# A change to a kernel

A Trainium2 kernel in raw Bass. Each change is traced through the code before it is run; then its result is given, and at the end why.

## The inputs

From the reference program:

~~~python
kernel_name = 'mk_adaln_ffn_d2_seqx_r8_b5ac9a'
~~~

The reference program's inputs, by name, type and shape:

~~~text
x: float32 [32, 32, 256]
itok_B_0_7: int32 [32]
fside_8xS_0: float32 [8, 32]
itok_B_1_198: int32 [32]
L0_cond_weights: float32 [8, 32, 32]
L0_ffn_w1: float32 [1024, 256]
L0_ffn_b1: float32 [1024]
L0_ffn_w2: float32 [256, 1024]
L0_ffn_b2: float32 [256]
L1_cond_weights: float32 [200, 32, 32]
L1_ffn_wa: float32 [256, 16]
L1_ffn_rg: float32 [16, 256, 128]
L1_ffn_rgb: float32 [16, 128]
L1_ffn_rw1: float32 [16, 256, 128]
L1_ffn_rb1: float32 [16, 128]
L1_ffn_rw2: float32 [16, 128, 256]
L1_ffn_rb2: float32 [16, 256]
L1_ffn_sg: float32 [2, 256, 128]
L1_ffn_sgb: float32 [2, 128]
L1_ffn_sw1: float32 [2, 256, 128]
L1_ffn_sb1: float32 [2, 128]
L1_ffn_sw2: float32 [2, 128, 256]
L1_ffn_sb2: float32 [2, 256]
~~~

## The kernel

This version passes the check below. Parts that the changes do not touch are left out, as marked.

~~~python
import numpy as np
import concourse.bass as bass
from concourse import mybir
from contextlib import ExitStack
P = 128
B, C, D = 32, 32, 256
NT = B * C // P
BT = P // C
KD = D // P
F1 = 1024
KF = F1 // P
E, SH, TOPK = 16, 2, 2
F = 128
N0, N1 = 8, 200
EPS_RMS, EPS_Q, QMAX = 1e-6, 1e-5, 127.0
MAGIC = 1.5 * 2.0 ** 23
GROUPS = (0, 3), (3, 6), (6, 8)
HALF = NT // 2
NW = B * C * TOPK // P
NP = NW + E - 1
NPX = NP + 1
LAG_SUM = 1
POOL_SUMS = (0, 3, 5)
RING = 4
AHEAD = 6
FIRST_LOADS = 2
TURN = 20
HIDS, QBUF = 3, 2
PICKED = 2
WCOLS = 3 * D
DO = 2 * D
GB, UB = DO, DO + 1
def gate_at(k):
    return 2 * F * k
def up_at(k):
    return 2 * F * k + F
def adaln_moe(nc, x, idx, idxrow, table0, tab0, table1, w1t, b1, w2t, b2, wa, wshared, bshared, wfirst, wlast, bdown, out):
    f32, bf16, i32, u32 = mybir.dt.float32, mybir.dt.bfloat16, mybir.dt.int32, mybir.dt.uint32
    ALU, ACT, AX = mybir.AluOpType, mybir.ActivationFunctionType, mybir.AxisListType
    ctx = ExitStack()
    with ctx:
        def sb(name, shape, dt=f32):
            return ctx.enter_context(nc.sbuf_tensor(name, shape, dt))
        def ps(name, shape, dt=f32):
            return ctx.enter_context(nc.psum_tensor(name, shape, dt))
        def sem(name):
            return ctx.enter_context(nc.semaphore(name))
        def sems(name, n):
            return [sem(f"{name}{i}") for i in range(n)]
        y_rows = nc.dram_tensor("y_rows", [NT * P, D], f32).ap()
        token_out = nc.dram_tensor("token_out", [NT * P * TOPK, D], f32).ap()
        idx_sb = sb("idx_sb", [P, NT], i32)
        idx_row = sb("idx_row", [1, 2, B], i32)
        idxf = sb("idxf", [P, NT])
        sidx = sb("sidx", [P, N0])
        tab0_sb = sb("tab0_sb", [P, C + 1, N0])
# ... lines 57 to 64 left out
        y_sb = sb("y_sb", [P, NT, D])
        yT_sb = sb("yT_sb", [P, KD, NT, P])
        raw = sb("raw", [P, 2 * KD * F1])
        w1_sb = raw[:, 0:KD * F1].rearrange("p (k o) -> p k o", k=KD)
        w2_sb = raw[:, KD * F1:].rearrange("p (k o) -> p k o", k=KF)
        xrT = raw[:, :].rearrange("p (w k n) -> p w k n", w=NW, k=KD)
        w1s = sb("w1s", [P, KD, F1], bf16)
        w2s = sb("w2s", [P, KF, D], bf16)
        wabs = sb("wabs", [P, 2])
        wmean = sb("wmean", [P, 2])
        b1_sb = sb("b1_sb", [P, F1])
        b2_sb = sb("b2_sb", [P, D])
        wa_sb = sb("wa_sb", [P, KD, E])
        bdr = sb("bdr", [P, D])
        ones_f = sb("ones_f", [P, P])
        ones_b = sb("ones_b", [P, P], bf16)
        zeros_b = sb("zeros_b", [P, NT * E], bf16)
        before_b = sb("before_b", [P, P], bf16)
        ident_f = sb("ident_f", [P, P])
        h0 = sb("h0", [P, NT, D])
        st = [sb(f"stats{n}", [P, 8, NT]) for n in range(2)]
        halfneg = sb("halfneg", [P, NT])
        wnow = sb("wnow", [P, AHEAD, DO + 2])
        wdown = sb("wdown", [P, E, D])
        picked = wdown[:, :, :].rearrange("p (g k) n -> p g (k n)", k=TOPK)
        stage = sb("stage", [P, (HIDS + 2) * F1 + F1 // 2])
        hid = stage[:, 0:HIDS * F1].rearrange("p (g n) -> p g n", n=F1)
        pre = stage[:, HIDS * F1:(HIDS + 2) * F1].rearrange("p (g n) -> p g n", n=F1)
        warm = sb("warm", [P, 2])
        junk = stage[:, (HIDS + 2) * F1:(HIDS + 2) * F1 + F1 // 2].bitcast(bf16)
        rq0 = sb("rq0", [P, 2, D])
        qT0 = sb("qT0", [P, 2, KD, P], bf16)
        qT1 = sb("qT1", [P, QBUF, KF, P], bf16)
        aff = sb("aff", [P, NT, E])
        top = sb("top", [P, NT, 8])
        topi = sb("topi", [P, NT, 8], u32)
        topf = sb("topf", [P, NT, TOPK])
        prob = sb("prob", [P, NT, TOPK])
# ... lines 103 to 108 left out
        after = sb("after", [E, 1])
# ... lines 110 to 125 left out
        named_f = sb("named_f", [P, NW])
        dest = sb("dest", [P, NW], i32)
        token = sb("token", [P, NW], i32)
        wtf = sb("wtf", [P, NPX])
        pair_e = sb("pair_e", [P, NPX], i32)
        pair_w = sb("pair_w", [P, NPX], i32)
        edge = sb("edge", [P, NPX])
        at_row = sb("at_row", [P, NPX])
# ... lines 134 to 137 left out
        combined = sb("combined", [P, NT, E + SH])
        combT = sb("combT", [P, NT * P])
        rr = sb("rr", [P, NW, D])
        wsh = sb("wsh", [P, SH, WCOLS])
        bsh = sb("bsh", [P, 2, SH])
        base = x1_sb
        shy = stage[:, HIDS * F1:(HIDS + 2) * F1].rearrange("p (e n) -> p e n", e=SH)
        shg = stage[:, 2 * F1:3 * F1].rearrange("p (b n) -> p b n", b=2)
        xr = stage[:, 0:RING * D].rearrange("p (s n) -> p s n", s=RING)
        gl = stage[:, F1:F1 + 2 * F].rearrange("p (b n) -> p b n", b=2)
        gT = stage[:, F1 + 2 * F:F1 + 5 * F].rearrange("p (b n) -> p b n", b=3)
        hits = yT_sb[:, :, :, :].rearrange("p k g n -> p (k g n)")[:, 0:PICKED * C * N0].rearrange("p (b c s) -> p b c s", b=PICKED, s=N0)
        sides = yT_sb[:, KD - 1, NT - 1, 0:NT * N0].rearrange("p (g s) -> p g s", s=N0)
        res = h0
        SS, AMAX, VAR, RINV, LIM, SCALE, DEQ = range(7)
        S = [ps(f"S{i}", [P, 512]) for i in range(2)]
        T = [ps(f"T{i}", [P, 512]) for i in range(2)]
        M = [ps(f"M{i}", [P, 1024]) for i in range(2)]
        Q = M[1][:, :].rearrange("p (k m) -> p k m", m=P)
        def T_f(i, n):
            return T[i][:, 0:n * P].rearrange("p (k m) -> p k m", m=P)
        def group(names):
            return (sem(n) for n in names.split())
        d_idx, d_tab, d_w1, d_w2, d_b, d_bx, d_wa, d_wsh, d_bias = group("d_idx d_tab d_w1 d_w2 d_b d_bx d_wa d_wsh d_bias")
        d_row, d_y, d_down, d_sent, d_out = group("d_row d_y d_down d_sent d_out")
        d_x, d_blk0, d_blk1 = sems("d_x", 2), sems("d_blk0_", NT), sems("d_blk1_", NT)
        d_now, d_xr = sems("d_now", AHEAD), sems("d_xr", RING)
        d_pick = sems("d_pick", NT)
        p_const, p_pow, p_zero, p_xb, p_own, p_sum, p_rq0, p_rq1, p_past, p_named, p_pad = group(
            "p_const p_pow p_zero p_xb p_own p_sum p_rq0 p_rq1 p_past p_named p_pad")
        v_own, v_empty, v_same, v_side, v_blk0, v_mean, v_abs, v_var, v_scale0, v_scale1, v_take = group(
            "v_own v_empty v_same v_side v_blk0 v_mean v_abs v_var v_scale0 v_scale1 v_take")
        v_pre, v_max1, v_x1, v_chosen, v_prob, v_count, v_col, v_row, v_token, v_pair, v_pairs, v_mask, v_comb = group(
            "v_pre v_max1 v_x1 v_chosen v_prob v_count v_col v_row v_token v_pair v_pairs v_mask v_comb")
        v_shy, v_base, v_g, v_acc = group("v_shy v_base v_g v_acc")
        v_res = sems("v_res", NT)
        a_sign, a_h0, a_sq0, a_gelu, a_sq1, a_q1, a_y, a_yT, a_aff, a_shg, a_gl, a_xrT, a_scaled, a_ends, a_sig, a_comb = group(
            "a_sign a_h0 a_sq0 a_gelu a_sq1 a_q1 a_y a_yT a_aff a_shg a_gl a_xrT a_scaled a_ends a_sig a_comb")
        t_mean, t_c0, t_turn0, t_turn1, t_turny, t_mm1, t_mm2, t_c1, t_logit, t_count, t_place, t_ends, t_named, t_pairs = group(
            "t_mean t_c0 t_turn0 t_turn1 t_turny t_mm1 t_mm2 t_c1 t_logit t_count t_place t_ends t_named t_pairs")
        t_sg, t_su, t_base, t_xr, t_gate, t_up, t_dn, t_comb = group("t_sg t_su t_base t_xr t_gate t_up t_dn t_comb")
        P_MASK, P_FRONT, P_ALL = 2, 4, 17
        def group_of(g):
            return next(q for q, (c, end) in enumerate(GROUPS) if g < end)
        def tile_at(i, lag):
            return i - lag if 0 <= i - lag < NT else None
        STEPS = range(NT)
        LOGITS = {5: 0, 6: 1, 7: 2}
        FRONT_H0, FRONT_SCALE = {0: 2, 1: 3}, {0: 2, 2: 3}
        POWS = {(0, 0): 1, (0, 1): 2}
        VARS = {(0, 0): 1, (0, 1): 2}
        for i in STEPS:
            if i % 2:
                VARS[1, i // 2] = len(VARS) + 1
            if i in FRONT_SCALE:
                VARS[0, FRONT_SCALE[i]] = len(VARS) + 1
        for i in STEPS:
            if i % 2:
                POWS[1, i // 2] = len(POWS) + 1
            if i in FRONT_SCALE:
                POWS[0, FRONT_SCALE[i]] = len(POWS) + 1
        def logit_bank(q):
            return M[0][:, 0:512] if q == 1 else T[0][:, :]
        LAST = 2 * SH - 1
        def shared_gates(n):
            return S[1][:, :] if n % 2 else M[0][:, 0:512]
        def shared_ups(n):
            return T[0][:, :] if n == LAST else T[1][:, :] if n % 2 else M[0][:, 512:1024]
        def base_bank(g):
            return (M[0][:, 0:D], M[0][:, 512:512 + D], M[1][:, 0:D], M[1][:, 512:512 + D],
                    T[0][:, 0:D], T[1][:, 0:D], S[1][:, 0:D], S[0][:, 0:D])[g]
        def fetch(eng, g):
            eng.dma_start(picked[:, g, :], token_out[g * P * TOPK:(g + 1) * P * TOPK, :].rearrange("(p k) d -> p (k d)", k=TOPK)
                          ).then_inc(d_pick[g], 16)
        block = ctx.enter_context(nc.Block())
        @block.sync
        def _(sp):
# ... lines 215 to 218 left out
            def blocks(layer, blk, table, last, g, landed):
                whose = nc.values_load_multi_w_load_instructions(
                    idx_row[0:1, layer, g * BT:(g + 2) * BT], engines=[mybir.EngineType.SP], min_val=0, max_val=last,
                    skip_runtime_bounds_check_because="the conditions name rows of the table")[1]
                for n in range(2 * BT):
                    c = slice(n % BT * C, (n % BT + 1) * C)
                    sp.dma_start(blk[c, g + n // BT, c], table[bass.ds(whose[n], 1), :, :].rearrange("a c d -> (a c) d")
                                 ).then_inc(landed[g + n // BT], 16)
# ... lines 227 to 244 left out
            for t in range(NP):
                if t % 8 == 0:
                    experts = nc.values_load_multi_w_load_instructions(
                        pair_e[0:1, t:min(t + 8, NP)], engines=[mybir.EngineType.SP], min_val=0, max_val=E - 1,
                        skip_runtime_bounds_check_because="the pairs name each expert at least once, in order")[1]
                if t == FIRST_LOADS:
# ... lines 251 to 263 left out
        def _(pool):
            nc.gpsimd.iota(sidx[:, :], [[1, N0]], base=0, channel_multiplier=0,
                           allow_small_or_imprecise_dtypes=True).then_inc(p_const, 1)
            nc.gpsimd.memset(blk0[:, PICKED:, :], 0.0).then_inc(p_zero, 1)
            own = 0
            def made(ins):
                nonlocal own
                own += 1
                ins.then_inc(p_own, 1)
                pool.wait_ge(p_own, own)
            made(nc.gpsimd.memset(blkmask[:, :], 1.0))
            made(nc.gpsimd.affine_select(out=blkmask[:, :], in_=blkmask[:, :], pattern=[[-C, BT]], compare_op=ALU.is_ge,
                                         fill=0.0, base=0, channel_multiplier=1))
            nc.gpsimd.affine_select(out=blkmask[:, :], in_=blkmask[:, :], pattern=[[C, BT]], compare_op=ALU.is_ge,
                                    fill=0.0, base=C - 1, channel_multiplier=-1).then_inc(p_const, 1)
            made(nc.gpsimd.memset(ident_f[:, :], 0.0))
            nc.gpsimd.affine_select(out=ident_f[:, :], in_=ident_f[:, :], pattern=[[-1, P]], compare_op=ALU.not_equal,
                                    fill=1.0, base=0, channel_multiplier=1).then_inc(p_const, 1)
            nc.gpsimd.memset(halfneg[:, :], -0.5).then_inc(p_const, 1)
            nc.gpsimd.memset(blk1[:, :, :], 0.0).then_inc(p_zero, 1)
            def pair(p):
                return slice(2 * p, 2 * p + 2)
            def inverse_root(layer, p):
                pool.wait_ge(v_var, VARS[layer, p])
                nc.gpsimd.tensor_tensor(st[layer][:, RINV, pair(p)], st[layer][:, VAR, pair(p)], halfneg[:, pair(p)], ALU.pow).then_inc(p_pow, 1)
            def biased_rows(g):
                pool.wait_ge(d_bx, 16)
                pool.wait_ge(d_x[g // HALF], 16)
                nc.gpsimd.tensor_tensor(base[:, g, :], x_sb[:, g, :], b2_sb[:, :], ALU.add).then_inc(p_xb, 1)
            def quantised0(g):
                pool.wait_ge(v_scale0, g // 2 + 1)
                if g >= 2:
                    pool.wait_ge(t_turn0, g - 1)
                nc.gpsimd.tensor_scalar(rq0[:, g % 2, :], h0[:, g, :], st[0][:, SCALE, g:g + 1], MAGIC, ALU.mult, ALU.add).then_inc(p_rq0, 1)
            def quantised1(g):
                pool.wait_ge(v_scale1, g + 1)
                pool.wait_ge(a_sq1, g + 1)
                nc.gpsimd.tensor_scalar(hid[:, g % HIDS, :], hid[:, g % HIDS, :], st[1][:, SCALE, g:g + 1], MAGIC, ALU.mult, ALU.add
                                        ).then_inc(p_rq1, 1)
            pool.wait_ge(p_const, P_FRONT)
            made(nc.gpsimd.memset(before_b[:, :], 0.0))
            nc.gpsimd.affine_select(out=before_b[:, :], in_=before_b[:, :], pattern=[[-1, P]], compare_op=ALU.is_ge,
                                    fill=1.0, base=0, channel_multiplier=1).then_inc(p_const, 1)
            nc.gpsimd.memset(combined[:, :, E:E + SH], 1.0).then_inc(p_const, 1)
            nc.gpsimd.memset(zeros_b[:, :], 0.0).then_inc(p_const, 1)
            made(nc.gpsimd.memset(cntb[:, :], 1.0))
            made(nc.gpsimd.memset(lows[:, :], 0.5 - P / 2))
            made(nc.gpsimd.memset(lows[0:E, :], 0.0))
            nc.gpsimd.affine_select(out=lows[0:E, :], in_=lows[0:E, :], pattern=[[-1, E]], compare_op=ALU.is_ge,
                                    fill=1.0, base=0, channel_multiplier=1).then_inc(p_const, 1)
            made(nc.gpsimd.memset(lowi[:, :], 0.0))
            nc.gpsimd.affine_select(out=lowi[:, :], in_=lowi[:, :], pattern=[[-1, E]], compare_op=ALU.is_ge,
                                    fill=1.0, base=-1, channel_multiplier=1).then_inc(p_const, 1)
            nc.gpsimd.iota(eidx[:, :], [[1, E]], base=0, channel_multiplier=0,
                           allow_small_or_imprecise_dtypes=True).then_inc(p_const, 1)
            nc.gpsimd.iota(tidx[:, :], [[1, NPX]], base=0, channel_multiplier=0,
                           allow_small_or_imprecise_dtypes=True).then_inc(p_const, 1)
            nc.gpsimd.iota(after[:, :], [[0, 1]], base=1, channel_multiplier=1,
                           allow_small_or_imprecise_dtypes=True).then_inc(p_const, 1)
            nc.gpsimd.iota(part[:, :], [[0, 1]], base=0, channel_multiplier=1,
                           allow_small_or_imprecise_dtypes=True).then_inc(p_const, 1)
            nc.gpsimd.iota(iota_s[:, :], [[1, P]], base=0, channel_multiplier=0,
                           allow_small_or_imprecise_dtypes=True).then_inc(p_const, 1)
            nc.gpsimd.iota(iota_w[:, :], [[-P, NW]], base=0, channel_multiplier=0,
                           allow_small_or_imprecise_dtypes=True).then_inc(p_const, 1)
            nc.gpsimd.iota(value[:, 0, :], [[TOPK * P, NT], [0, TOPK]], base=0, channel_multiplier=0,
                           allow_small_or_imprecise_dtypes=True).then_inc(p_const, 1)
            nc.gpsimd.iota(value[:, 1, :], [[0, NT], [1, TOPK]], base=0, channel_multiplier=TOPK,
                           allow_small_or_imprecise_dtypes=True).then_inc(p_const, 1)
            for pad in (bdr, combT):
                nc.gpsimd.memset(pad[:, :], 0.0).then_inc(p_pad, 1)
# ... lines 335 to 351 left out
            def sum_rows(g):
                pool.wait_ge(a_y, g + 1)
                nc.gpsimd.tensor_tensor(base[:, g, :], x1_sb[:, g, :], y_sb[:, g, :], ALU.add).then_inc(p_sum, 1)
            for g in range(NT - 2):
                sum_rows(g)
            pool.wait_ge(a_ends, 1)
            made(nc.gpsimd.tensor_scalar(ends[:, 1:2], ends[:, 0:1], 0.5 - P / 2, 1.0 / P, ALU.add, ALU.mult))
            made(nc.gpsimd.tensor_scalar(ends[:, 2:3], ends[:, 1:2], MAGIC, None, ALU.add))
            made(nc.gpsimd.tensor_scalar(ends[:, 3:4], ends[:, 2:3], -MAGIC, float(NW - 1), ALU.add, ALU.min))
            nc.gpsimd.tensor_scalar(past[:, :], tidx[0:E, :], ends[:, 3:4], after[:, :], ALU.subtract, ALU.is_ge).then_inc(p_past, 1)
            pool.wait_ge(v_col, 1)
            for n in range(2):
                nc.gpsimd.tensor_tensor(named[:, :, n, :], incol[:, :, :], value[:, n, :].unsqueeze(2).to_broadcast([P, NT * TOPK, NW]),
                                        ALU.mult).then_inc(p_named, 1)
            pool.wait_ge(v_token, 1)
            pool.wait_ge(d_y, 16 * NT)
            pool.wait_ge(t_turn1, NT)
            for w in range(NW):
                if w >= RING:
                    pool.wait_ge(t_xr, w - RING + 1)
                nc.gpsimd.indirect_dma_start(xr[:, w % RING, :], None, y_rows,
                                             bass.IndirectOffsetOnAxis(ap=token[:, w:w + 1], axis=0)).then_inc(d_xr[w % RING], 16)
            for g in range(NT - 2, NT):
                sum_rows(g)
            for w in range(NW):
                pool.wait_ge(v_acc, w + E)
                nc.gpsimd.indirect_dma_start(token_out, bass.IndirectOffsetOnAxis(ap=dest[:, w:w + 1], axis=0),
                                             rr[:, w, :], None).then_inc(d_sent, 16)
            for n, g in enumerate(POOL_SUMS):
                pool.wait_ge(v_base, g + 1)
                pool.wait_ge(a_scaled, n + 1)
                made(nc.gpsimd.tensor_tensor(base[:, g, :], base[:, g, :], picked[:, g, 0:D], ALU.add))
                nc.gpsimd.tensor_tensor(res[:, g, :], base[:, g, :], picked[:, g, D:2 * D], ALU.add).then_inc(v_res[g], 1)
        @block.scalar
        def _(act):
# ... lines 387 to 392 left out
            def rows0(p):
                act.wait_ge(v_side, 1)
                for g in (2 * p, 2 * p + 1):
                    act.wait_ge(t_c0, g + 1)
                    nc.scalar.activation(h0[:, g, :], S[g % 2][:, 0:D], ACT.Identity, bias=side0[:, g:g + 1]).then_inc(a_h0, 1)
                for g in (2 * p, 2 * p + 1):
                    act.wait_ge(a_h0, g + 1)
                    nc.scalar.activation(junk[:, 0:D], h0[:, g, :], ACT.Square, accum_out=st[0][:, SS, g:g + 1]).then_inc(a_sq0, 1)
                    act.wait_ge(a_sq0, g + 1)
            def shared_gate(n):
                act.wait_ge(d_wsh, 16 * (SH + 1))
                act.wait_ge(t_sg, n + 1)
                if n >= 2:
                    act.wait_ge(v_shy, n - 1)
                nc.scalar.activation(shg[:, n % 2, :], shared_gates(n), ACT.Gelu, bias=bsh[:, 0, n % SH:n % SH + 1]).then_inc(a_shg, 1)
            act.wait_ge(v_empty, 1)
            nc.scalar.activation(warm[:, 0:1], ones_f[:, 0:1], ACT.Gelu)
            rows0(0)
            act.wait_ge(d_w1, 16)
            nc.scalar.activation(w1s[:, :, :], w1_sb, ACT.Sign).then_inc(a_sign, 1)
            act.wait_ge(d_w2, 16)
            nc.scalar.activation(w2s[:, :, :], w2_sb, ACT.Sign).then_inc(a_sign, 1)
            rows0(1)
            def rows_out(g):
                act.wait_ge(t_c1, g + 1)
                nc.scalar.activation(y_sb[:, g, :], S[1][:, 0:D], ACT.Copy).then_inc(a_y, 1)
            def quantised(g):
                act.wait_ge(t_turn1, g + 1)
                if g >= QBUF:
                    act.wait_ge(t_mm2, g - QBUF + 1)
                nc.scalar.activation(qT1[:, g % QBUF, :, :], Q, ACT.Copy, bias=-MAGIC).then_inc(a_q1, 1)
            def out_turned(g):
                act.wait_ge(t_turny, g + 1)
                nc.scalar.activation(yT_sb[:, :, g, :], T_f(1, KD), ACT.Copy).then_inc(a_yT, 1)
            def affinity(q):
                n = len(range(*GROUPS[q]))
                act.wait_ge(t_logit, GROUPS[q][1])
                nc.scalar.activation(aff[:, slice(*GROUPS[q]), :], logit_bank(q)[:, 0:n * E].rearrange("p (g e) -> p g e", e=E),
                                     ACT.Copy).then_inc(a_aff, 1)
            for i in STEPS:
                act.wait_ge(v_pre, i + 1)
                if i >= HIDS:
                    act.wait_ge(t_turn1, i - HIDS + 1)
                nc.scalar.activation(hid[:, i % HIDS, :], pre[:, i % 2, :], ACT.Gelu).then_inc(a_gelu, 1)
                act.wait_ge(a_gelu, i + 1)
                nc.scalar.activation(junk[:, :], hid[:, i % HIDS, :], ACT.Square, accum_out=st[1][:, SS, i:i + 1]).then_inc(a_sq1, 1)
                act.wait_ge(a_sq1, i + 1)
                if i >= 3:
                    rows_out(i - 3)
# ... lines 442 to 458 left out
            act.wait_ge(t_ends, 1)
            nc.scalar.activation(ends[:, 0:1], M[1][0:E, 768:769], ACT.Copy).then_inc(a_ends, 1)
            act.wait_ge(v_chosen, len(GROUPS))
            nc.scalar.activation(sig[:, :, :], top[:, :, 0:TOPK], ACT.Sigmoid).then_inc(a_sig, 1)
# ... lines 463 to 466 left out
            def rows_turned(w):
                act.wait_ge(t_xr, w + 1)
                nc.scalar.activation(xrT[:, w, :, :], T_f(w % 2, KD), ACT.Copy).then_inc(a_xrT, 1)
            def gate(t):
                act.wait_ge(d_now[t % AHEAD], 16 * (t // AHEAD + 1))
                act.wait_ge(t_gate, t + 1)
                if t >= 2:
                    act.wait_ge(v_g, t - 1)
                nc.scalar.activation(gl[:, t % 2, :], M[1 - t % 2][:, 0:P], ACT.Gelu, bias=wnow[:, t % AHEAD, GB:GB + 1]).then_inc(a_gl, 1)
            def combined_turned():
                for h in range(2):
                    act.wait_ge(p_pad, 2)
                    act.wait_ge(t_comb, h + 1)
                    nc.scalar.activation(combT[0:E + SH, h * 4 * P:(h + 1) * 4 * P], T[h][0:E + SH, :], ACT.Copy).then_inc(a_comb, 1)
            rows_turned(0)
            rows_turned(1)
# ... lines 483 to 499 left out
        def _(dve):
            own = 0
            def then(ins):
                nonlocal own
                own += 1
                ins.then_inc(v_own, 1)
                dve.wait_ge(v_own, own)
            nc.vector.memset(ones_f[:, :], 1.0).then_inc(v_empty, 1)
            nc.vector.memset(ones_b[:, :], 1.0)
            dve.wait_ge(p_const, P_MASK)
            dve.wait_ge(d_idx, 16)
            then(nc.vector.tensor_copy(idxf[:, :], idx_sb[:, :]))
# ... lines 512 to 515 left out
            def block0(g):
                nc.vector.tensor_tensor(blk0[:, g, :].rearrange("p (q c) -> p q c", q=BT),
                                        cond0[:, g, :].unsqueeze(1).to_broadcast([P, BT, C]),
                                        blkmask[:, :].unsqueeze(2).to_broadcast([P, BT, C]), ALU.mult).then_inc(v_blk0, 1)
            def select(g):
                then(nc.vector.tensor_tensor(hits[:, g, :, :], tab0_sb[:, 0:C, :],
                                             same[:, g, :].unsqueeze(1).to_broadcast([P, C, N0]), ALU.mult))
                then(nc.vector.tensor_reduce(cond0[:, g, :], hits[:, g, :, :], AX.X, ALU.add))
                block0(g)
            def sides0():
                then(nc.vector.tensor_tensor(sides, tab0_sb[:, C, :].unsqueeze(1).to_broadcast([P, NT, N0]), same[:, :, :], ALU.mult))
                nc.vector.tensor_reduce(side0[:, :], sides, AX.X, ALU.add).then_inc(v_side, 1)
            def pair(p):
                return slice(2 * p, 2 * p + 2)
            def maxima0(p):
                for g in (2 * p, 2 * p + 1):
                    dve.wait_ge(a_h0, g + 1)
                    last = nc.vector.tensor_reduce(st[0][:, AMAX, g:g + 1], h0[:, g, :], AX.X, ALU.max, apply_absolute_value=True)
                then(last)
            def scale(layer, c, width, signal):
                s = st[layer]
                then(nc.vector.tensor_scalar(s[:, LIM, c], s[:, AMAX, c], EPS_Q * EPS_RMS ** 0.5 * width ** 0.5, 1.0 / QMAX, ALU.max, ALU.mult))
                nc.vector.reciprocal(s[:, SCALE, c], s[:, LIM, c]).then_inc(signal, 1)
            def weight_sum(n):
                dve.wait_ge((d_w1, d_w2)[n], 16)
                nc.vector.tensor_reduce(wabs[:, n:n + 1], (w1_sb, w2_sb)[n].rearrange("p k o -> p (k o)"), AX.X, ALU.add,
                                        apply_absolute_value=True).then_inc(v_abs, 1)
            def mean(n, width):
                dve.wait_ge(t_mean, n + 1)
                nc.vector.tensor_scalar(wmean[:, n:n + 1], T[1][:, n * 256:n * 256 + 1], width ** -0.5 / (D * F1), None, ALU.mult).then_inc(v_mean, 1)
                dve.wait_ge(v_mean, n + 1)
            def variance(layer, p, width):
                dve.wait_ge((a_sq0, a_sq1)[layer], 2 * p + 2)
                nc.vector.tensor_scalar(st[layer][:, VAR, pair(p)], st[layer][:, SS, pair(p)], 1.0 / width, EPS_RMS, ALU.mult, ALU.add).then_inc(v_var, 1)
            def factor(layer, p):
                s = st[layer]
                dve.wait_ge(p_pow, POWS[layer, p])
                then(nc.vector.scalar_tensor_tensor(s[:, DEQ, pair(p)], s[:, LIM, pair(p)], wmean[:, layer:layer + 1], s[:, RINV, pair(p)],
                                                    ALU.mult, ALU.mult))
            def taken0(g):
                dve.wait_ge(t_turn0, g + 1)
                if g >= 2:
                    dve.wait_ge(t_mm1, g - 1)
                nc.vector.tensor_scalar(qT0[:, g % 2, :, :], T_f(0, KD), -MAGIC, None, ALU.add).then_inc(v_take, 1)
            def scaled0(p):
                maxima0(p)
                scale(0, pair(p), D, v_scale0)
                variance(0, p, D)
            select(0)
            select(1)
            sides0()
            scaled0(0)
            weight_sum(0)
            taken0(0)
            mean(0, D)
            taken0(1)
            weight_sum(1)
            def shared(n):
                dve.wait_ge(a_shg, n + 1)
                dve.wait_ge(t_su, n + 1)
                nc.vector.scalar_tensor_tensor(shy[:, n % SH, (n // SH) * 4 * P:(n // SH + 1) * 4 * P], shared_ups(n),
                                               bsh[:, 1, n % SH:n % SH + 1], shg[:, n % 2, :], ALU.add, ALU.mult).then_inc(v_shy, 1)
            def choose(q):
                c, n = range(*GROUPS[q]), len(range(*GROUPS[q]))
                G = slice(*GROUPS[q])
# ... lines 581 to 587 left out
                then(nc.vector.tensor_copy(topf[:, G, :], topi[:, G, 0:TOPK]))
                dve.wait_ge(p_const, P_ALL)
                then(nc.vector.tensor_tensor(oneh[:, G, :, :], topf[:, G, :].unsqueeze(3).to_broadcast([P, n, TOPK, E]),
                                             eidx[:, :].unsqueeze(1).unsqueeze(1).to_broadcast([P, n, TOPK, E]), ALU.is_equal))
                nc.vector.tensor_tensor(chosen[:, G, :], oneh[:, G, 0, :], oneh[:, G, 1, :], ALU.add).then_inc(v_chosen, 1)
            dve.wait_ge(d_b, 16)
            def pre1(g):
                if g % 2 == 0:
                    factor(0, g // 2)
                dve.wait_ge(t_mm1, g + 1)
                if g >= 2:
                    dve.wait_ge(a_gelu, g - 1)
                nc.vector.scalar_tensor_tensor(pre[:, g % 2, :], M[0][:, :], st[0][:, DEQ, g:g + 1], b1_sb[:, :],
                                               ALU.mult, ALU.add).then_inc(v_pre, 1)
            def rows1(g):
                if g % 2 == 0:
                    factor(1, g // 2)
                dve.wait_ge(t_mm2, g + 1)
                dve.wait_ge(p_xb, g + 1)
                nc.vector.scalar_tensor_tensor(x1_sb[:, g, :], S[0][:, 0:D], st[1][:, DEQ, g:g + 1], base[:, g, :],
                                               ALU.mult, ALU.add).then_inc(v_x1, 1)
            pre1(0)
            scaled0(1)
            for i in STEPS:
# ... lines 612 to 615 left out
                dve.wait_ge(a_gelu, i + 1)
                nc.vector.tensor_reduce(st[1][:, AMAX, i:i + 1], hid[:, i % HIDS, :], AX.X, ALU.max, apply_absolute_value=True).then_inc(v_max1, 1)
                dve.wait_ge(v_max1, i + 1)
                scale(1, slice(i, i + 1), F1, v_scale1)
# ... lines 620 to 651 left out
            then(nc.vector.tensor_copy(dest[:, :], named_f[:, :]))
            nc.vector.tensor_scalar(token[:, :], dest[:, :], 1, None, ALU.arith_shift_right).then_inc(v_token, 1)
            shared(0)
            shared(1)
# ... lines 656 to 660 left out
            then(nc.vector.tensor_tensor(mask[:, :], at_row[:, 0:NP], edge[:, 1:NPX], ALU.is_lt))
            nc.vector.tensor_tensor(mask[:, :], mask[:, :], from_[:, :], ALU.mult).then_inc(v_mask, 1)
            shared(2)
            def rest(g):
                dve.wait_ge(t_base, g + 1)
                dve.wait_ge(p_sum, g + 1)
                nc.vector.tensor_tensor(base[:, g, :], base[:, g, :], base_bank(g), ALU.add).then_inc(v_base, 1)
            def windows(t, n):
                return nc.values_load_multi_w_load_instructions(
                    pair_w[0:1, t:t + n], engines=[mybir.EngineType.DVE], min_val=0, max_val=NW - 1,
                    skip_runtime_bounds_check_because="the pairs name each window at least once, in order")[1]
            def gated(t):
                dve.wait_ge(d_now[t % AHEAD], 16 * (t // AHEAD + 1))
                dve.wait_ge(t_up, t + 1)
                dve.wait_ge(a_gl, t + 1)
                if t >= 3:
                    dve.wait_ge(t_dn, t - 2)
                nc.vector.scalar_tensor_tensor(gT[:, t % 3, :], M[1 - t % 2][:, 512:512 + P], wnow[:, t % AHEAD, UB:UB + 1], gl[:, t % 2, :],
                                               ALU.add, ALU.mult).then_inc(v_g, 1)
            def accumulate(t, w):
                dve.wait_ge(t_dn, t + 1)
                if t:
                    dve.wait_ge(v_acc, t)
                here = rr[:, bass.ds(w, 1), :].rearrange("p a n -> p (a n)")
                nc.vector.scalar_tensor_tensor(here, S[t % 2][:, 0:D], mask[:, t:t + 1], here, ALU.mult, ALU.add).then_inc(v_acc, 1)
            def weights():
                dve.wait_ge(a_sig, 1)
                then(nc.vector.tensor_tensor(psum2[:, :], sig[:, :, 0], sig[:, :, 1], ALU.add))
                then(nc.vector.reciprocal(psum2[:, :], psum2[:, :]))
                nc.vector.tensor_tensor(prob[:, :, :], sig[:, :, :], psum2[:, :].unsqueeze(2).to_broadcast([P, NT, TOPK]), ALU.mult).then_inc(v_prob, 1)
                dve.wait_ge(v_prob, 1)
                then(nc.vector.tensor_tensor(share[:, :, :], oneh[:, :, :, :].rearrange("p g k e -> p (g k) e"),
                                             prob[:, :, :].rearrange("p g k -> p (g k)").unsqueeze(2).to_broadcast([P, NT * TOPK, E]), ALU.mult))
                both = share[:, :, :].rearrange("p (g k) e -> p g k e", k=TOPK)
                nc.vector.tensor_tensor(combined[:, :, 0:E], both[:, :, 0, :], both[:, :, 1, :], ALU.add).then_inc(v_comb, 1)
# ... lines 696 to 709 left out
            def combine(g):
                dve.wait_ge(v_base, g + 1)
                dve.wait_ge(d_pick[g], 16)
                then(nc.vector.scalar_tensor_tensor(base[:, g, :], picked[:, g, 0:D], prob[:, g, 0:1], base[:, g, :], ALU.mult, ALU.add))
                nc.vector.scalar_tensor_tensor(res[:, g, :], picked[:, g, D:2 * D], prob[:, g, 1:2], base[:, g, :],
                                               ALU.mult, ALU.add).then_inc(v_res[g], 1)
            shared(LAST)
            for g in range(NT):
# ... lines 718 to 720 left out
            for g in range(NT - LAG_SUM, NT):
                if g not in POOL_SUMS:
                    combine(g)
        @block.tensor
        def _(pe):
            def mm(o, l, r, start=True, stop=True):
                return nc.tensor.matmul(o, l, r, start=start, stop=stop)
            def mean(n):
                pe.wait_ge(v_abs, n + 1)
                mm(T[1][:, n * 256:n * 256 + 1], ones_f[:, :], wabs[:, n:n + 1]).then_inc(t_mean, 1)
            def condition0(p):
                for g in (2 * p, 2 * p + 1):
                    if g < PICKED:
                        pe.wait_ge(v_blk0, g + 1)
                    else:
                        pe.wait_ge(d_blk0[g], 16 * BT)
                        pe.wait_ge(a_h0, g - 1)
                    pe.wait_ge(d_x[g // HALF], 16)
                    mm(S[g % 2][:, 0:D], blk0[:, g, :], x_sb[:, g, :]).then_inc(t_c0, 1)
            def turn0(g):
                pe.wait_ge(p_rq0, g + 1)
                if g:
                    pe.wait_ge(v_take, g)
                for k in range(KD):
                    last = nc.tensor.transpose(T_f(0, KD)[:, k, :], rq0[:, g % 2, k * P:(k + 1) * P], ident_f[:, :])
                last.then_inc(t_turn0, 1)
            def up0(g):
                pe.wait_ge(v_take, g + 1)
                if g:
                    pe.wait_ge(v_pre, g)
                for n in range(2):
                    for k in range(KD):
                        last = mm(M[0][:, n * 512:(n + 1) * 512], qT0[:, g % 2, k, :], w1s[:, k, n * 512:(n + 1) * 512], k == 0, k == KD - 1)
                last.then_inc(t_mm1, 1)
            def shared(n, gate, half):
                e, o = n % SH, n // SH * 4 * P + half * 2 * P
                at_ = gate_at if gate else up_at
                if not half:
                    if n == 0 and gate:
                        pe.wait_ge(d_wsh, 16 * (SH + 1))
                        pe.wait_ge(a_aff, 2)
                    elif n == 1:
                        pe.wait_ge(*((a_y, NT) if gate else (a_yT, NT)))
# ... lines 764 to 767 left out
                bank = shared_gates(n) if gate else shared_ups(n)
                for k in range(KD):
                    last = mm(bank[:, half * 2 * P:(half + 1) * 2 * P], wsh[:, e, at_(k):at_(k) + F],
                              yT_sb[:, k, o // P:o // P + 2, :], k == 0, k == KD - 1)
                if half:
                    last.then_inc(t_sg if gate else t_su, 1)
            R = M[1][:, 0:NT * E].rearrange("p (g e) -> p g e", e=E)
            def count(q):
                pe.wait_ge(v_chosen, q + 1)
                pe.wait_ge(p_const, P_ALL)
                pe.wait_ge(a_q1, NT)
                G = range(*GROUPS[q])
                for g in G:
# ... lines 781 to 790 left out
            condition0(0)
            pe.wait_ge(p_const, P_FRONT)
            turn0(0)
            mean(0)
            turn0(1)
            pe.wait_ge(a_sign, 1)
            up0(0)
            condition0(1)
            up0(1)
            condition0(2)
            turn0(2)
            turn0(3)
            condition0(3)
            def down0(g):
                pe.wait_ge(a_q1, g + 1)
                if g:
                    pe.wait_ge(v_x1, g)
                else:
                    pe.wait_ge(a_h0, NT)
                    pe.wait_ge(a_sign, 2)
                for k in range(KF):
                    last = mm(S[0][:, 0:D], qT1[:, g % QBUF, k, :], w2s[:, k, :], k == 0, k == KF - 1)
                last.then_inc(t_mm2, 1)
            def turn1(g):
                if g:
                    pe.wait_ge(a_q1, g)
                pe.wait_ge(p_rq1, g + 1)
                for k in range(KF):
                    last = nc.tensor.transpose(Q[:, k, :], hid[:, g % HIDS, k * P:(k + 1) * P], ident_f[:, :])
                last.then_inc(t_turn1, 1)
            def turny(g):
                pe.wait_ge(a_y, g + 1)
                if g:
                    pe.wait_ge(a_yT, g)
                else:
                    pe.wait_ge(v_mean, 2)
                for k in range(KD):
                    last = nc.tensor.transpose(T_f(1, KD)[:, k, :], y_sb[:, g, k * P:(k + 1) * P], ident_f[:, :])
                last.then_inc(t_turny, 1)
            def condition1(g):
                pe.wait_ge(v_x1, g + 1)
                pe.wait_ge(d_blk1[g], 16 * BT)
                if g:
                    pe.wait_ge(a_y, g)
                mm(S[1][:, 0:D], blk1[:, g, :], x1_sb[:, g, :]).then_inc(t_c1, 1)
            def logits(g):
                q = group_of(g)
                pe.wait_ge(a_yT, g + 1)
                if q == 0:
                    pe.wait_ge(v_take, NT)
                    pe.wait_ge(d_wa, 16)
                elif q == 1:
# ... lines 843 to 845 left out
                c = g - GROUPS[q][0]
                for k in range(KD):
                    last = mm(logit_bank(q)[:, c * E:(c + 1) * E], yT_sb[:, k, g, :], wa_sb[:, k, :], k == 0, k == KD - 1)
                last.then_inc(t_logit, 1)
            for i in STEPS:
# ... lines 851 to 910 left out
            def turn_rows(w):
                pe.wait_ge(d_xr[w % RING], 16 * (w // RING + 1))
                if w >= 2:
                    pe.wait_ge(a_xrT, w - 1)
                elif w == 0:
                    pe.wait_ge(v_token, 1)
                else:
                    pe.wait_ge(v_shy, 2)
                for k in range(KD):
                    last = nc.tensor.transpose(T_f(w % 2, KD)[:, k, :], xr[:, w % RING, k * P:(k + 1) * P], ident_f[:, :])
                last.then_inc(t_xr, 1)
            def first(t, w, at_, o, signal):
                for k in range(KD):
                    last = mm(M[1 - t % 2][:, o:o + P], wnow[:, t % AHEAD, at_(k):at_(k) + F],
                              xrT[:, bass.ds(w, 1), k, :].rearrange("p a n -> p (a n)"), k == 0, k == KD - 1)
                last.then_inc(signal, 1)
            def down(t, e):
                pe.wait_ge(v_g, t + 1)
                if t >= 2:
                    pe.wait_ge(v_acc, t - 1)
                elif t:
                    pe.wait_ge(a_shg, 2 * SH)
                else:
                    pe.wait_ge(v_mask, 1)
                mm(S[t % 2][:, 0:D], gT[:, t % 3, :], wdown[:, bass.ds(e, 1), :].rearrange("p a n -> p (a n)")).then_inc(t_dn, 1)
# ... lines 936 to 970 left out
            def rest(g):
                if g == 0:
                    pe.wait_ge(a_comb, 1)
                    pe.wait_ge(v_g, NP)
                elif g == 4:
                    pe.wait_ge(v_shy, 2 * SH)
                elif g >= 6:
                    pe.wait_ge(v_acc, NP - 7 + g)
                for e in range(SH):
                    mm(base_bank(g), shy[:, e, g * P:(g + 1) * P], wsh[:, e, DO:DO + D], e == 0, False)
                mm(base_bank(g), combT[:, g * P:(g + 1) * P], bdr[:, :], False, True).then_inc(t_base, 1)
# ... lines 982 to 986 left out
def pack_experts(g, u, d):
    n = g.shape[0]
    gu = np.stack([w.reshape(n, KD, P, F) for w in (g, u)], axis=3)
    return np.concatenate([gu.transpose(0, 2, 1, 3, 4).reshape(n, P, 2 * KD * F), d], axis=2)
def kernel(**inputs):
# ... lines 992 to 994 left out
    arrays = {
# ... lines 996 to 999 left out
        "tab0": np.tile(np.concatenate([v["L0_cond_weights"], v["fside_8xS_0"][:, :, None]], axis=2).transpose(1, 2, 0), (BT, 1, 1)),
# ... lines 1001 to 1015 left out
    args = [nc.dram_tensor(k, a.shape, mybir.dt.from_np(a.dtype), kind="ExternalInput").ap() for k, a in arrays.items()]
    out = nc.dram_tensor("out", [B * C, D], mybir.dt.float32, kind="ExternalOutput").ap()
# ... lines 1018 to 1021 left out
~~~

## The check

Each version is built for the chip and then run in the instruction-level simulator with its race detector on. The run must end, and the outputs must be finite and agree with the reference within bounds. A version can fail by a data race, a semaphore race, a deadlock, NaN or inf, wrong values, a read of memory that it has not written, or a refusal by the build. The simulator fills memory that was never written with NaN and refuses most reads of bytes that still belong to an earlier tile.

## Change 1, to the kernel above

~~~diff
--- before.py
+++ after.py
@@ -14,6 +14,8 @@
 N0, N1 = 8, 200
 EPS_RMS, EPS_Q, QMAX = 1e-6, 1e-5, 127.0
 MAGIC = 1.5 * 2.0 ** 23
+HALF_ONE = 1536.0
+CODE = MAGIC + 0x6600
 GROUPS = (0, 3), (3, 6), (6, 8)
 HALF = NT // 2
 NW = B * C * TOPK // P
@@ -35,7 +37,7 @@
 def up_at(k):
     return 2 * F * k + F
 def adaln_moe(nc, x, idx, idxrow, table0, tab0, table1, w1t, b1, w2t, b2, wa, wshared, bshared, wfirst, wlast, bdown, out):
-    f32, bf16, i32, u32 = mybir.dt.float32, mybir.dt.bfloat16, mybir.dt.int32, mybir.dt.uint32
+    f32, bf16, f16, i32, u32 = mybir.dt.float32, mybir.dt.bfloat16, mybir.dt.float16, mybir.dt.int32, mybir.dt.uint32
     ALU, ACT, AX = mybir.AluOpType, mybir.ActivationFunctionType, mybir.AxisListType
     ctx = ExitStack()
     with ctx:
@@ -81,6 +83,7 @@
         zeros_b = sb("zeros_b", [P, NT * E], bf16)
         before_b = sb("before_b", [P, P], bf16)
         ident_f = sb("ident_f", [P, P])
+        ident_h = sb("ident_h", [P, P], f16)
         h0 = sb("h0", [P, NT, D])
         st = [sb(f"stats{n}", [P, 8, NT]) for n in range(2)]
         halfneg = sb("halfneg", [P, NT])
@@ -153,7 +156,12 @@
         S = [ps(f"S{i}", [P, 512]) for i in range(2)]
         T = [ps(f"T{i}", [P, 512]) for i in range(2)]
         M = [ps(f"M{i}", [P, 1024]) for i in range(2)]
-        Q = M[1][:, :].rearrange("p (k m) -> p k m", m=P)
+        def Q(g):
+            return M[1][:, g % 2 * 512:(g % 2 + 1) * 512].bitcast(f16).rearrange("p (k m) -> p k m", m=P)
+        def Q0(g):
+            return T[0][:, g % 2 * P:(g % 2 + 1) * P].bitcast(f16).rearrange("p (k m) -> p k m", m=P)
+        def codes(words):
+            return words.bitcast(f16).rearrange("p (n h) -> p n h", h=2)[:, :, 0]
         def T_f(i, n):
             return T[i][:, 0:n * P].rearrange("p (k m) -> p k m", m=P)
         def group(names):
@@ -176,7 +184,7 @@
         t_mean, t_c0, t_turn0, t_turn1, t_turny, t_mm1, t_mm2, t_c1, t_logit, t_count, t_place, t_ends, t_named, t_pairs = group(
             "t_mean t_c0 t_turn0 t_turn1 t_turny t_mm1 t_mm2 t_c1 t_logit t_count t_place t_ends t_named t_pairs")
         t_sg, t_su, t_base, t_xr, t_gate, t_up, t_dn, t_comb = group("t_sg t_su t_base t_xr t_gate t_up t_dn t_comb")
-        P_MASK, P_FRONT, P_ALL = 2, 4, 17
+        P_MASK, P_FRONT, P_ALL = 2, 5, 18
         def group_of(g):
             return next(q for q, (c, end) in enumerate(GROUPS) if g < end)
         def tile_at(i, lag):
@@ -279,6 +287,8 @@
             made(nc.gpsimd.memset(ident_f[:, :], 0.0))
             nc.gpsimd.affine_select(out=ident_f[:, :], in_=ident_f[:, :], pattern=[[-1, P]], compare_op=ALU.not_equal,
                                     fill=1.0, base=0, channel_multiplier=1).then_inc(p_const, 1)
+            pool.wait_ge(p_const, P_MASK + 1)
+            nc.gpsimd.tensor_copy(ident_h[:, :], ident_f[:, :]).then_inc(p_const, 1)
             nc.gpsimd.memset(halfneg[:, :], -0.5).then_inc(p_const, 1)
             nc.gpsimd.memset(blk1[:, :, :], 0.0).then_inc(p_zero, 1)
             def pair(p):
@@ -294,11 +304,11 @@
                 pool.wait_ge(v_scale0, g // 2 + 1)
                 if g >= 2:
                     pool.wait_ge(t_turn0, g - 1)
-                nc.gpsimd.tensor_scalar(rq0[:, g % 2, :], h0[:, g, :], st[0][:, SCALE, g:g + 1], MAGIC, ALU.mult, ALU.add).then_inc(p_rq0, 1)
+                nc.gpsimd.tensor_scalar(rq0[:, g % 2, :], h0[:, g, :], st[0][:, SCALE, g:g + 1], CODE, ALU.mult, ALU.add).then_inc(p_rq0, 1)
             def quantised1(g):
                 pool.wait_ge(v_scale1, g + 1)
                 pool.wait_ge(a_sq1, g + 1)
-                nc.gpsimd.tensor_scalar(hid[:, g % HIDS, :], hid[:, g % HIDS, :], st[1][:, SCALE, g:g + 1], MAGIC, ALU.mult, ALU.add
+                nc.gpsimd.tensor_scalar(hid[:, g % HIDS, :], hid[:, g % HIDS, :], st[1][:, SCALE, g:g + 1], CODE, ALU.mult, ALU.add
                                         ).then_inc(p_rq1, 1)
             pool.wait_ge(p_const, P_FRONT)
             made(nc.gpsimd.memset(before_b[:, :], 0.0))
@@ -420,7 +430,7 @@
                 act.wait_ge(t_turn1, g + 1)
                 if g >= QBUF:
                     act.wait_ge(t_mm2, g - QBUF + 1)
-                nc.scalar.activation(qT1[:, g % QBUF, :, :], Q, ACT.Copy, bias=-MAGIC).then_inc(a_q1, 1)
+                nc.scalar.activation(qT1[:, g % QBUF, :, :], Q(g), ACT.Copy, bias=-HALF_ONE).then_inc(a_q1, 1)
             def out_turned(g):
                 act.wait_ge(t_turny, g + 1)
                 nc.scalar.activation(yT_sb[:, :, g, :], T_f(1, KD), ACT.Copy).then_inc(a_yT, 1)
@@ -556,7 +566,7 @@
                 dve.wait_ge(t_turn0, g + 1)
                 if g >= 2:
                     dve.wait_ge(t_mm1, g - 1)
-                nc.vector.tensor_scalar(qT0[:, g % 2, :, :], T_f(0, KD), -MAGIC, None, ALU.add).then_inc(v_take, 1)
+                nc.vector.tensor_scalar(qT0[:, g % 2, :, :], Q0(g), -HALF_ONE, None, ALU.add).then_inc(v_take, 1)
             def scaled0(p):
                 maxima0(p)
                 scale(0, pair(p), D, v_scale0)
@@ -739,10 +749,10 @@
                     mm(S[g % 2][:, 0:D], blk0[:, g, :], x_sb[:, g, :]).then_inc(t_c0, 1)
             def turn0(g):
                 pe.wait_ge(p_rq0, g + 1)
-                if g:
-                    pe.wait_ge(v_take, g)
+                if g >= 2:
+                    pe.wait_ge(v_take, g - 1)
                 for k in range(KD):
-                    last = nc.tensor.transpose(T_f(0, KD)[:, k, :], rq0[:, g % 2, k * P:(k + 1) * P], ident_f[:, :])
+                    last = nc.tensor.transpose(Q0(g)[:, k, :], codes(rq0[:, g % 2, k * P:(k + 1) * P]), ident_h[:, :])
                 last.then_inc(t_turn0, 1)
             def up0(g):
                 pe.wait_ge(v_take, g + 1)
@@ -812,11 +822,11 @@
                     last = mm(S[0][:, 0:D], qT1[:, g % QBUF, k, :], w2s[:, k, :], k == 0, k == KF - 1)
                 last.then_inc(t_mm2, 1)
             def turn1(g):
-                if g:
-                    pe.wait_ge(a_q1, g)
+                if g >= 2:
+                    pe.wait_ge(a_q1, g - 1)
                 pe.wait_ge(p_rq1, g + 1)
                 for k in range(KF):
-                    last = nc.tensor.transpose(Q[:, k, :], hid[:, g % HIDS, k * P:(k + 1) * P], ident_f[:, :])
+                    last = nc.tensor.transpose(Q(g)[:, k, :], codes(hid[:, g % HIDS, k * P:(k + 1) * P]), ident_h[:, :])
                 last.then_inc(t_turn1, 1)
             def turny(g):
                 pe.wait_ge(a_y, g + 1)
~~~

### Trace

1. The hunks in order.
 - Constants: `HALF_ONE = 1536.0` and `CODE = MAGIC + 0x6600`.
 - A new dtype name `f16`.
 - A new SBUF tensor `ident_h`, [128,128] fp16.
 - `Q` becomes `Q(g)`, one 512-word half of `M[1]` seen as fp16. `Q0(g)` is a 128-word part of `T[0]` seen as fp16. `codes` takes the even fp16 slots.
 - `P_FRONT` goes 4→5 and `P_ALL` 17→18.
 - Pool gains a wait on `p_const` and a `tensor_copy` into `ident_h`.
 - `quantised0` and `quantised1` add `CODE`.
 - ACT `quantised` reads `Q(g)` with bias -1536.
 - DVE `taken0` reads `Q0(g)` with -1536.
 - PE `turn0` waits `v_take` g-1 from g=2; it transposes fp16.
 - PE `turn1` waits `a_q1` g-1 from g=2; it transposes fp16.

2. Encoding. MAGIC is 12582912, bits 0x4B400000. Adding 0x6600 = 26112 gives 12609024, bits 0x4B406600, exact in fp32 since the spacing between 2^23 and 2^24 is 1. With integer q in about ±127 the low half is 0x6600+q. As fp16, 0x6600 has exponent field 25 and mantissa 512: 2^10 × 1.5 = 1536, with spacing 1 from 1024 to 2048. So the low half reads 1536+q exactly, and subtracting 1536 gives q. The offset 26112 is even, so ties round to the same q as before. Values hold.

3. Does `codes` pick the low half? A [128,128] fp32 slice becomes 256 fp16 slots; `(n h)` with h=2, index 0, gives slot 0 of each word, the low half of a little-endian word. Shape [128,128], step 2 elements. The start is 4-byte aligned, so the operand start is legal.

4. Output shapes. `Q0(g)`: 128 words = 256 fp16 = k 2 × m 128, equal to KD=2. `Q(g)`: 512 words = 1024 fp16 = 8 × 128, equal to KF=8. The Trainium skill's PSUM page says a 2-byte transpose writes pairs as whole words and never accumulates; each run here is 128 slots, unit step, starting on a 256-byte multiple, so each element lands at its own address. Input, identity and output are all fp16. DVE and ACT read PSUM in fp16 at aligned starts, and write bf16 into SBUF. These are legal.

5. `ident_h` and the counts. Before the copy, `p_const` gets sidx (1), blkmask (2), ident_f (3). `pool.wait_ge(p_const, P_MASK + 1)` asks for 3, so all three have completed before the copy reads `ident_f`. The copy gives 4 and halfneg 5; `P_FRONT` = 5 needs both. Nothing further increments `p_const` until Pool passes that same 5. PE executes `pe.wait_ge(p_const, P_FRONT)` before `turn0(0)`, so `ident_h` is written before its first use. One added increment fits 17→18. `ident_h` adds 256 bytes a partition; the full sum cannot be formed from the printed lines.

6. `turn1`, first trips. g=0 writes bank 0 of `M[1]`; g=1 writes bank 1 with no `a_q1` wait in `turn1`. Each half is 512 words = 2 KiB, exactly one bank, so different banks. g=2 waits `a_q1` ≥ 1, meaning `quantised(0)` finished reading bank 0. g=7 waits `a_q1` ≥ 6, which is `quantised(5)`, the last reader of bank 1. The buffers of `hid` are still guarded by `act.wait_ge(t_turn1, i - HIDS + 1)`. `count` still starts after `a_q1` NT. This pair is sound.

7. `turn0` is built alike, so is it equally sound? `Q0(0)` is words 0..127 and `Q0(1)` words 128..255 of `T[0]`. `T[0]` is [128, 512] fp32, 2 KiB a partition: one bank. Both halves therefore lie in the same bank and in all four quadrants. Bytes are disjoint, but the skill's PSUM page says a TensorE write and a VectorE read in one bank × quadrant collide even at disjoint columns, and hardware does not arbitrate.

8. Is `turn0(1)` ordered after `taken0(0)` by anything? PE order: `turn0(0)`, `mean(0)`, `turn0(1)`. The old `if g: pe.wait_ge(v_take, g)` made g=1 wait for `v_take` ≥ 1; the new text has no such wait at g=1. Its remaining waits:
 - `p_rq0` ≥ 2: Pool's `quantised0(1)` needs `v_scale0` ≥ 1, from `scaled0(0)` on DVE, which precedes `taken0(0)`. No order.
 - `mean(0)` waits `v_abs` ≥ 1, from `weight_sum(0)`, also before `taken0(0)` on DVE.
 So no chain starts at `v_take` 1.

9. The other direction: does `taken0(0)` wait for `turn0(1)`? It waits `t_turn0` ≥ 1, which `turn0(0)` alone meets. No. The two are unordered both ways.

10. Do they meet in time? `weight_sum(0)` reduces 2048 fp32 a partition and completes, incrementing `v_abs`. DVE then starts `taken0(0)`, its `t_turn0` wait normally already met. The same `v_abs` releases PE's one-column `mean(0)` and then two transposes of `turn0(1)` into `T[0]`, provided `p_rq0` has reached 2. Pool had the length of `weight_sum(0)` for that. So the overlap is close to what the code sets up, and it is unordered on any schedule.

11. Later trips. `turn0(2)` follows `up0(1)`, which waits `v_take` ≥ 2, so readers 0 and 1 are finished. `turn0(3)` waits only `v_take` ≥ 2, so `taken0(2)` reading words 0..127 is not ordered with its writes to words 128..255: the same defect. `turn0` for 4..7 and the matching `taken0` calls are left out. `rq0` reuse stays safe through `t_turn0`, and logits into `T[0]` still wait `v_take` NT.

12. Weighing. Encoding, shapes, dtypes, constant counts and the `M[1]` double buffer hold. The fault met first is `turn0(1)` writing bank `T[0]` while `taken0(0)` reads it, with the ordering wait removed; no byte is shared, so it is a bank conflict rather than an overwrite. The forecast is a data race at that bank. The remaining doubt is whether the checker orders accesses by bank or only by byte.

Verdict before the run: it fails with a data race (chance of passing: 23 in 100).

### Result

The version failed with a data race.

~~~text
PsumBankConflict: PSUM bank conflict (core 0): PE WRITE(T0) and the earlier DVE READ(T0) both use PSUM bank 2, partitions 0-31, and nothing orders them: the earlier instruction is DVE instruction #19 and engine PE is only synchronized with DVE instructions through #18.
Prior Instruction I-1454 : DVE TensorScalarPtr wait:S[t_turn0]>=1 out=[dt.bfloat16@qT0_set:[[512, 128], [1, 256]]] in=[dt.float16@T0_set:[[1024, 128], [1, 256]], -1536] op0=AluOpType.add reverse0=False op1=AluOpType.bypass reverse1=False apply_transpose=False is_tensor_scalar_addr=False is_scalar_tensor_tensor=False is_tensor_tensor_scan=False negate_second_output=False  update:S[v_take]++1
Current Instruction I-2303 :  PE Matmult wait:S[p_rq0]>=2 out=[dt.float16@T0_set+256:[[1024, 128], [1, 128]]] in=[dt.float16@ident_h_set:[[128, 128], [1, 128]], dt.float16@rq0_set+512:[[1024, 128], [2, 128]]] start_tensor_calc=True stop_tensor_calc=True is_transpose=True tile_size=(128, 128) tile_position=(0, 0) 
~~~

## Trying a fix

Steps 7 to 9 found it. The prior DVE instruction, #19, is `taken0(0)`, reading words 0..127 of T0; the current PE `Matmult`, at `T0_set+256` with `S[p_rq0]>=2`, is the first transpose of `turn0(1)`. PE knows DVE only through #18. The wait must again cover each previous read.

~~~diff
--- before.py
+++ after.py
@@ -750,6 +750,6 @@
             def turn0(g):
                 pe.wait_ge(p_rq0, g + 1)
-                if g >= 2:
-                    pe.wait_ge(v_take, g - 1)
+                if g:
+                    pe.wait_ge(v_take, g)
                 for k in range(KD):
                     last = nc.tensor.transpose(Q0(g)[:, k, :], codes(rq0[:, g % 2, k * P:(k + 1) * P]), ident_h[:, :])
~~~

With `v_take` ≥ g before every `turn0(g)` after the first, `taken0(g - 1)` has left bank `T[0]`; `t_turn0` orders the other direction. The same slip at `turn0(3)` closes too. This wait stood in the passing kernel, so no deadlock should come from it. `M[1]` keeps its two separate banks. The remaining risk is a fault the first stop hid: fp16 transposes, the `p_const` counts, or a left-out line that relied on the old `turn1` wait. Chance of passing: 86 in 100.

The patched version passed the check.

The run confirms that `if g:` with `pe.wait_ge(v_take, g)` clears the conflict and that the fp16 codes, the counts and the looser `turn1` pass; the patched version was not run on a chip. The patch cures the fault and keeps the fp16 transposes. It gives up the overlap of `turn0(g)` with `taken0(g - 1)`. Moving one half of `Q0` to a bank free at that time could keep it, but no run tested that.

## Why change 1 failed

The deciding rule is in the Trainium skill's page on PSUM: two engines may not touch one bank × quadrant at the same time, even at disjoint columns. Before the change, `if g: pe.wait_ge(v_take, g)` kept each `turn0(g)` behind `taken0(g-1)`. That page measures a matmul write against a VectorE read as `PSUM_COLLISION`, status 1004, with wrong data read, so a chip whose timing overlaps them is harmed. This kernel on a chip: not run.

The trace in hindsight. Steps 7 to 9 decided it, and they hold. The result settles step 12's doubt: between two engines in PSUM, the checker orders accesses by bank × quadrant, not only by byte. The looser `turn1` of step 6, with its halves in different banks, stands unchanged in the patched version and passes the check. Step 11's second fault, `turn0(3)` against `taken0(2)`, is absent there, since g=3 waits for `v_take` 3. Step 10's overlap in time was an estimate; the message needs only the missing order. Step 11 left the calls for tiles 4 to 7 open, as their lines are left out. The calls `taken0(2)` and `taken0(3)` are not printed either, so from `turn0(3)` on, reading `v_take` ≥ g as the end of `taken0(g - 1)` rests on left-out lines that call `taken0` in tile order.

To carry over. When a change double-buffers a PSUM target and relaxes the wait that freed it, check that the two buffers lie in different 2 KiB banks (or quadrants), not merely in different bytes.
